# A change to a kernel

A Trainium2 kernel in Tile for eight cores. Each change is traced through the code before it is run; then its result is given, and at the end why.

## The inputs

From the reference program:

~~~python
kernel_name = 'mk_xattn_seq_d2_seqx_r2_ea539b'
~~~

The reference program's inputs, by name, type and shape, before any split over the cores:

~~~text
x: bfloat16 [4, 1024, 512]
ctx_768: bfloat16 [4, 1024, 384]
L0_xattn_Wq: bfloat16 [512, 1024]
L0_xattn_Wk: bfloat16 [384, 1024]
L0_xattn_Wv: bfloat16 [384, 1024]
L0_xattn_Wo: bfloat16 [1024, 512]
L0_xattn_bo: bfloat16 [512]
L0_xattn_gamma: bfloat16 [512]
L0_xattn_beta: bfloat16 [512]
L1_xattn_norm_w: bfloat16 [512]
L1_xattn_wq: bfloat16 [512, 512]
L1_xattn_wkv: bfloat16 [384, 1024]
L1_xattn_wout: bfloat16 [512, 512]
~~~

## The kernel

This version passes the check below.

~~~python
import ml_dtypes
import numpy as np
from collections import deque
from contextlib import ExitStack
from concourse import bass, mybir
from concourse.libnrt import PhysicalAddress, logical_to_physical_core_id
from concourse.kernels.custom_comms.operand import get_peer_info
F32 = mybir.dt.float32
BF = mybir.dt.bfloat16
ALU = mybir.AluOpType
ACTF = mybir.ActivationFunctionType
AX = mybir.AxisListType
ET = mybir.EngineType
P = 128
SHIFT = 30.0
RMIN, RMAX = 1e-36, 1e30
GROUPS = [list(range(8))]
def input_shard_spec():
    return {
        "x": (("core_a", "core_b"), "hbm", None),
        "ctx_768": (("core_a", "core_b"), "hbm", None),
    }
def _rope_tables():
    inv_freq = 1.0 / 10000.0 ** (np.arange(0, 32, 2, dtype=np.float32) / 32)
    t = np.arange(1024, dtype=np.float32)
    fr = np.einsum("i,j->ij", t, inv_freq).astype(np.float32)
    c, s = np.cos(fr), np.sin(fr)
    return np.ascontiguousarray(np.concatenate([c, c, -s, s], axis=-1).astype(ml_dtypes.bfloat16))
def _phys(arm, rank):
    base = arm.logical - arm.logical % 8
    phys = logical_to_physical_core_id(base + rank, arm.node_id_4)
    return PhysicalAddress.from_phys(phys, node_id=arm.node_id_4)
def _peer(arm, sender, rank):
    return get_peer_info(sender, _phys(arm, rank))
def kernel(tc, ins, outs):
    nc = tc.nc
    out = outs[0]
    pid = nc.sync.partition_id()
    half = pid % 2
    x_d = ins["x"].rearrange("a t d -> (a t) d")
    ctx_d = ins["ctx_768"].rearrange("a t d -> (a t) d")
    rope = nc.inline_tensor(_rope_tables(), name="rope_tab")
    ident_d = nc.inline_tensor(np.eye(128).astype(ml_dtypes.bfloat16), name="ident_tab")
    with ExitStack() as es:
        sb = es.enter_context(tc.tile_pool(name="sb", bufs=1))
        wk2 = es.enter_context(tc.tile_pool(name="wk2", bufs=2))
        pP = es.enter_context(tc.tile_pool(name="pP", bufs=6))
        psS = es.enter_context(tc.psum_pool(name="psS", bufs=3))
        psA = es.enter_context(tc.psum_pool(name="psA", bufs=1))
        psM = es.enter_context(tc.psum_pool(name="psM", bufs=1))
        mhalf = sb.tile([P, 16], F32, name="mhalf")
        nc.gpsimd.memset(mhalf[:], -0.5)
        ident = sb.tile([P, P], BF, name="ident")
        gb = sb.tile([P, 8], F32, name="gb")
        gam, bet = gb[:, 0:4], gb[:, 4:8]
        nw = sb.tile([P, 4], F32, name="nw")
        bo = sb.tile([P, 512], BF, name="bo")
        x_sb = sb.tile([P, 4, 512], BF, name="x_sb")
        ctx_sb = sb.tile([P, 4, 384], BF, name="ctx_sb")
        wk_sb = sb.tile([P, 3, 1024], BF, name="wk_sb")
        wq_sb = sb.tile([P, 4, 1024], BF, name="wq_sb", tag="wq")
        wv_sb = sb.tile([P, 3, 1024], BF, name="wv_sb")
        wo_sb = sb.tile([P, 8, 512], BF, name="wo_sb")
        w1q_sb = sb.tile([P, 4, 512], BF, name="w1q_sb")
        w1kv_sb = sb.tile([P, 3, 1024], BF, name="w1kv_sb")
        w1o_sb = sb.tile([P, 4, 512], BF, name="w1o_sb")
        rtab = sb.tile([P, 4, 4, 16], BF, name="rtab")
        x_r = x_d[:, :].rearrange("(n p) d -> p n d", p=P)
        ctx_r = ctx_d[:, :].rearrange("(n p) d -> p n d", p=P)
        wk_r = ins["L0_xattn_Wk"].rearrange("(k p) n -> p k n", p=P)
        wq_r = ins["L0_xattn_Wq"].rearrange("(k p) n -> p k n", p=P)
        wv_r = ins["L0_xattn_Wv"].rearrange("(k p) n -> p k n", p=P)
        small = sb.tile([P, 12], BF, name="small")
        nc.sync.dma_start(x_sb[:, 0:2, :], x_r[:, 0:2, :])
        nc.scalar.dma_start(ident[:], ident_d[:, :])
        nc.scalar.dma_start(ctx_sb[:], ctx_r)
        with nc.allow_non_contiguous_dma(reason="small"):
            nc.sync.dma_start(small[:, 0:4], ins["L0_xattn_gamma"].rearrange("(k p) -> p k", p=P))
            nc.sync.dma_start(small[:, 4:8], ins["L0_xattn_beta"].rearrange("(k p) -> p k", p=P))
        nc.sync.dma_start(wk_sb[:, :, 0:256], wk_r[:, :, 0:256])
        nc.scalar.dma_start(wq_sb[:, :, 0:256], wq_r[:, :, 0:256])
        nc.sync.dma_start(wv_sb[:, :, 0:512], wv_r[:, :, 0:512])
        nc.sync.dma_start(wk_sb[:, :, 256:1024], wk_r[:, :, 256:1024])
        nc.sync.dma_start(wq_sb[:, :, 256:1024], wq_r[:, :, 256:1024])
        nc.sync.dma_start(x_sb[:, 2:4, :], x_r[:, 2:4, :])
        nc.sync.dma_start(wv_sb[:, :, 512:1024], wv_r[:, :, 512:1024])
        with nc.allow_non_contiguous_dma(reason="small"):
            nc.sync.dma_start(small[:, 8:12], ins["L1_xattn_norm_w"].rearrange("(k p) -> p k", p=P))
        nc.sync.dma_start(bo[:], ins["L0_xattn_bo"].rearrange("(o n) -> o n", o=1).broadcast_to([P, 512]))
        nc.sync.dma_start(rtab[:].rearrange("p n a b -> p n (a b)"),
                          rope[bass.ds(half * 512, 512), :].rearrange("(n p) c -> p n c", p=P))
        nc.sync.dma_start(w1kv_sb[:], ins["L1_xattn_wkv"].rearrange("(k p) n -> p k n", p=P))
        nc.sync.dma_start(wo_sb[:], ins["L0_xattn_Wo"].rearrange("(k p) n -> p k n", p=P))
        nc.sync.dma_start(w1q_sb[:], ins["L1_xattn_wq"].rearrange("(k p) n -> p k n", p=P))
        nc.sync.dma_start(w1o_sb[:], ins["L1_xattn_wout"].rearrange("(k p) n -> p k n", p=P))
        KN, VN = 4 * 512, 4 * 8 * 65
        ctxT = sb.tile([P, 3, 512], BF, name="ctxT")
        hT = sb.tile([P, 4, 512], BF, name="hT", tag="hT")
        KVo = [sb.tile([P, KN + VN], BF, name=f"KVo{g}") for g in range(2)]
        KVr = [sb.tile([P, KN + VN], BF, name=f"KVr{g}") for g in range(2)]
        QT = sb.tile([P, 8, 512], BF, name="QT")
        part = [sb.tile([P, 8, 260], F32, name="part0", tag="part"), sb.tile([P, 4, 260], F32, name="part1")]
        cur = {}
        def alloc_o():
            cur["O"] = sb.tile([P, 4, 1024], BF, name="O", tag="O")
            cur["OT"] = sb.tile([P, 8, 512], BF, name="OT", tag="OT")
        alloc_o()
        x1 = sb.tile([P, 4, 512], F32, name="x1")
        K1N, V1N = 4 * 512, 4 * 16 * 33
        KV1o = sb.tile([P, K1N + V1N], BF, name="KV1o")
        KV1r = sb.tile([P, K1N + V1N], BF, name="KV1r")
        Q1T = sb.tile([P, 4, 4, 128], BF, name="Q1T")
        q1n = sb.tile([P, 4, 512], BF, name="q1n")
        k1n = sb.tile([P, 4, 512], BF, name="k1n", tag="k1n")
        rec = sb.tile([P, 128], F32, name="rec")
        R0 = rec[:, 0:64].rearrange("p (h q) -> p h q", q=4)
        R1 = rec[:, 64:128].rearrange("p (q h) -> p q h", q=4)
        okm = sb.tile([P, 128], BF, name="okm")
        ok = sb.tile([P, 2], F32, name="ok")
        okb = sb.tile([P, 2], BF, name="okb")
        okall = sb.tile([P, 8, 2], BF, name="okall")
        okc = sb.tile([P, 1], BF, name="okc")
        ones = sb.tile([P, 1], BF, name="ones")
        nc.vector.memset(ones[:], 1.0)
        count = sb.tile([1, 1], mybir.dt.int32, name="count")
        def kt_ap(t, g, p4):
            return t[g][:, p4 * 512:(p4 + 1) * 512]
        def v_ap(t, g):
            return t[g][:, KN:KN + VN].rearrange("p (k h d) -> p k h d", k=4, d=65)
        def v1_ap(t):
            return t[:, K1N:K1N + V1N].rearrange("p (k h d) -> p k h d", k=4, d=33)
        for g in range(2):
            nc.vector.memset(v_ap(KVo, g)[:, :, :, 64:65], 1.0)
        nc.vector.memset(v1_ap(KV1o)[:, :, :, 32:33], 1.0)
        def ring(name, shape, dt):
            return psS.tile(shape, dt, name=name, tag="S")
        def mbank(name, shape, dt):
            return psM.tile(shape, dt, name=name, tag="M")
        def ecopy(eng, dst, src):
            if eng == "a":
                nc.scalar.copy(dst, src)
            else:
                nc.vector.tensor_copy(dst, src)
        st = sb.tile([P, 4, 6], F32, name="st")
        mv = sb.tile([P, 4, 2], F32, name="mv")
        rstd = sb.tile([P, 4], F32, name="rstd")
        xh = sb.tile([P, 4, 512], BF, name="xh", tag="xh")
        def ln_stats(b):
            for n in (2 * b, 2 * b + 1):
                nc.vector.bn_stats(st[:, n, :], x_sb[:, n, :])
                nc.vector.bn_aggr(mv[:, n, :], st[:, n, :])
            sl = slice(2 * b, 2 * b + 2)
            nc.vector.tensor_scalar(rstd[:, sl], mv[:, sl, 1], 1e-5, None, ALU.add)
            nc.gpsimd.tensor_tensor(rstd[:, sl], rstd[:, sl], mhalf[:, 0:2], ALU.pow)
        def ln_apply(b):
            for n in (2 * b, 2 * b + 1):
                nc.vector.tensor_scalar(xh[:, n, :], x_sb[:, n, :], mv[:, n, 0:1], rstd[:, n:n + 1],
                                        ALU.subtract, ALU.mult)
        man = tc.manual_schedule(engines={ET.PE, ET.Activation, ET.DVE, ET.Pool})
        man.__enter__()
        warm = sb.tile([P, 512], BF, name="warm", tag="raw0")
        nc.vector.memset(warm[:], 0.0)
        wps = ring("warm", [P, 512], F32)
        for _ in range(9):
            nc.tensor.matmul(wps[:], lhsT=warm[:, 0:P], rhs=warm[:], start=True, stop=True)
        ln_stats(0)
        ln_apply(0)
        nc.gpsimd.tensor_copy(gb[:], small[:, 0:8])
        def t_ctx():
            pa = ring("tp", [P, 1024], BF)
            pb = ring("tp", [P, 512], BF)
            for k in range(3):
                for n in range(4):
                    t, c = (pa, k * 4 + n) if k < 2 else (pb, n)
                    nc.tensor.transpose(t[:, c * P:(c + 1) * P], ctx_sb[:, n, k * P:(k + 1) * P], ident[:])
            nc.scalar.copy(ctxT[:, 0:2, :].rearrange("p k c -> p (k c)"), pa[:])
            nc.scalar.copy(ctxT[:, 2, :], pb[:])
        def h_evac(b, k, src, e):
            o = hT[:, k, b * 256:(b + 1) * 256]
            if e == "a":
                nc.scalar.activation(o, src, ACTF.Identity, bias=bet[:, k:k + 1], scale=gam[:, k:k + 1])
            else:
                nc.vector.tensor_scalar(o, src, gam[:, k:k + 1], bet[:, k:k + 1], ALU.mult, ALU.add)
        def t_h0():
            ps = [ring("tp", [P, 512], BF) for _ in range(2)]
            for n in range(2):
                for k in range(4):
                    nc.tensor.transpose(ps[k % 2][:, (k // 2) * 256 + n * P:(k // 2) * 256 + (n + 1) * P],
                                        xh[:, n, k * P:(k + 1) * P], ident[:])
            for k in range(4):
                h_evac(0, k, ps[k % 2][:, (k // 2) * 256:(k // 2 + 1) * 256], "va"[k % 2])
        def t_h1():
            ps = mbank("tp", [P, 1024], BF)
            for k in range(4):
                for n in range(2):
                    nc.tensor.transpose(ps[:, (k * 2 + n) * P:(k * 2 + n + 1) * P],
                                        xh[:, 2 + n, k * P:(k + 1) * P], ident[:])
            for k in range(4):
                h_evac(1, k, ps[:, k * 256:(k + 1) * 256], "va"[k % 2])
            yield 0
        def q_proj(b, p0, np_, e, al=mbank):
            ps = al("qp", [P, np_, 256], F32)
            for i in range(np_):
                p = p0 + i
                for k in range(4):
                    nc.tensor.matmul(ps[:, i, :], lhsT=wq_sb[:, k, p * P:(p + 1) * P],
                                     rhs=hT[:, k, b * 256:(b + 1) * 256], start=(k == 0), stop=(k == 3))
                if i < np_ - 1:
                    yield 1
            ecopy(e, QT[:, p0:p0 + np_, b * 256:(b + 1) * 256], ps[:])
            yield 0
        def k_proj(p0, np_, e, al=mbank):
            ps = al("kp", [P, np_, 512], F32)
            for i in range(np_):
                p = p0 + i
                for k in range(3):
                    nc.tensor.matmul(ps[:, i, :], lhsT=wk_sb[:, k, p * P:(p + 1) * P],
                                     rhs=ctxT[:, k, :], start=(k == 0), stop=(k == 2))
                if i < np_ - 1:
                    yield 1
            o = (p0 % 4) * 512
            ecopy(e, KVo[p0 // 4][:, o:o + 512 * np_], ps[:].rearrange("p a c -> p (a c)"))
            yield 0
        def v_proj(kt0, g, e):
            ps = ring("vp", [P, 2, 512], F32)
            for i in range(2):
                kt = kt0 + i
                for k in range(3):
                    nc.tensor.matmul(ps[:, i, :], lhsT=ctxT[:, k, kt * P:(kt + 1) * P],
                                     rhs=wv_sb[:, k, g * 512:(g + 1) * 512], start=(k == 0), stop=(k == 2))
            ecopy(e, v_ap(KVo, g)[:, kt0:kt0 + 2, :, 0:64], ps[:].rearrange("p a (h d) -> p a h d", d=64))
            yield 0
        def ot_tr(b, g, al=mbank):
            ps = al("otp", [P, 4, 256], BF)
            for i in range(4):
                p = 4 * g + i
                for n in range(2):
                    nc.tensor.transpose(ps[:, i, n * P:(n + 1) * P], cur["O"][:, 2 * b + n, p * P:(p + 1) * P], ident[:])
            nc.vector.tensor_copy(cur["OT"][:, 4 * g:4 * g + 4, b * 256:(b + 1) * 256], ps[:])
            yield 0
        rst = sb.tile([P, 4, 6], F32, name="rst")
        rmv = sb.tile([P, 4, 2], F32, name="rmv")
        rr = sb.tile([P, 4], F32, name="rr")
        xn = sb.tile([P, 4, 512], BF, name="xn", tag="xh")
        xnT = sb.tile([P, 4, 512], BF, name="xnT")
        def wo_proj(q):
            ps = mbank("wo", [P, 512], F32)
            for p in range(8):
                nc.tensor.matmul(ps[:], lhsT=cur["OT"][:, p, q * P:(q + 1) * P], rhs=wo_sb[:, p, :],
                                 start=(p == 0), stop=(p == 7))
                if p % 2 and p < 7:
                    yield 1
            nc.vector.scalar_tensor_tensor(x1[:, q, :], ps[:], 0.125, x1[:, q, :], ALU.mult, ALU.add)
            def post():
                nc.vector.bn_stats(rst[:, q, :], x1[:, q, :])
                nc.vector.bn_aggr(rmv[:, q, :], rst[:, q, :])
                yield 1
                nc.vector.scalar_tensor_tensor(rr[:, q:q + 1], rmv[:, q, 0:1], rmv[:, q, 0:1], rmv[:, q, 1:2],
                                               ALU.mult, ALU.add)
                nc.vector.tensor_scalar(rr[:, q:q + 1], rr[:, q:q + 1], 1e-5, None, ALU.add)
                nc.gpsimd.tensor_tensor(rr[:, q:q + 1], rr[:, q:q + 1], mhalf[:, 0:1], ALU.pow)
                nc.gpsimd.tensor_scalar(xn[:, q, :], x1[:, q, :], rr[:, q:q + 1], 0.0, ALU.mult, ALU.add)
                yield 2
            vq.appendleft([0, post(), ("xn", q)])
            yield 0
        def xn_tr(q, al=mbank):
            ps = al("tp", [P, 512], BF)
            for k in range(4):
                nc.tensor.transpose(ps[:, k * P:(k + 1) * P], xn[:, q, k * P:(k + 1) * P], ident[:])
            nc.vector.tensor_copy(xnT[:, :, q * P:(q + 1) * P], ps[:].rearrange("p (k c) -> p k c", k=4))
            yield 0
        done = set()
        vq = deque()
        def rope_norm(raw, tab, dst, qscale, eng, gap, wait):
            t1 = wk2.tile([P, 512], BF, name="t1", tag="t1")
            t2 = wk2.tile([P, 512], BF, name="t2", tag="t2")
            ss = wk2.tile([P, 16], F32, name="ss", tag="ss")
            rnb = wk2.tile([P, 16], BF, name="rnb", tag="rnb")
            r4 = raw[:].rearrange("p (h a d) -> p h a d", a=2, d=16)
            o4 = t2[:].rearrange("p (h a d) -> p h a d", a=2, d=16)
            cosb = tab[:, 0:2, :].rearrange("p a d -> p (a d)").unsqueeze(1).broadcast_to([P, 16, 32])
            nsb = tab[:, 2, :].unsqueeze(1).broadcast_to([P, 16, 16])
            psb = tab[:, 3, :].unsqueeze(1).broadcast_to([P, 16, 16])
            eng.tensor_tensor(t1[:].rearrange("p (h d) -> p h d", d=32),
                              raw[:].rearrange("p (h d) -> p h d", d=32), cosb, ALU.mult)
            nc.vector.tensor_tensor(o4[:, :, 0, :], r4[:, :, 1, :], nsb, ALU.mult)
            nc.vector.tensor_tensor(o4[:, :, 1, :], r4[:, :, 0, :], psb, ALU.mult)
            yield gap
            nc.vector.tensor_tensor(t1[:], t1[:], t2[:], ALU.add)
            nc.vector.tensor_tensor(t2[:], t1[:], t1[:], ALU.mult)
            yield 1
            nc.vector.tensor_reduce(ss[:], t2[:].rearrange("p (h d) -> p h d", d=32), AX.X, ALU.add)
            nc.vector.tensor_scalar(ss[:], ss[:], 1e-24, qscale, ALU.max, ALU.mult)
            nc.gpsimd.tensor_tensor(rnb[:], ss[:], mhalf[:], ALU.pow)
            nc.gpsimd.tensor_tensor(dst.rearrange("p (h d) -> p h d", d=32), t1[:].rearrange("p (h d) -> p h d", d=32),
                                    rnb[:].unsqueeze(2).broadcast_to([P, 16, 32]), ALU.mult)
            yield wait
        def k1_proj(kt, e):
            ps = ring("k1p", [P, 512], F32)
            for k in range(3):
                nc.tensor.matmul(ps[:], lhsT=ctxT[:, k, kt * P:(kt + 1) * P], rhs=w1kv_sb[:, k, 0:512],
                                 start=(k == 0), stop=(k == 2))
            kv = wk2.tile([P, 512], BF, name="raw", tag="raw")
            ecopy(e, kv[:], ps[:])
            vq.append([0, rope_norm(kv, rtab[:, kt], k1n[:, kt, :], 1.0, nc.gpsimd, 2, 5), ("k1", kt)])
            yield 0
        def v1_proj(kt, e):
            ps = ring("v1p", [P, 512], F32)
            for k in range(3):
                nc.tensor.matmul(ps[:], lhsT=ctxT[:, k, kt * P:(kt + 1) * P], rhs=w1kv_sb[:, k, 512:1024],
                                 start=(k == 0), stop=(k == 2))
            ecopy(e, v1_ap(KV1o)[:, kt, :, 0:32], ps[:].rearrange("p (h d) -> p h d", d=32))
            yield 0
        def k1_tr(kt):
            ps = mbank("k1t", [P, 4, P], BF)
            for t in range(4):
                nc.tensor.transpose(ps[:, t, :], k1n[:, kt, t * P:(t + 1) * P], ident[:])
            nc.vector.tensor_copy(KV1o[:, 0:K1N].rearrange("p (t c) -> p t c", t=4)[:, :, kt * P:(kt + 1) * P], ps[:])
            yield 0
        def q1_proj(q):
            ps = mbank("q1p", [P, 512], F32)
            for k in range(4):
                nc.tensor.matmul(ps[:], lhsT=xnT[:, k, q * P:(q + 1) * P], rhs=w1q_sb[:, k, :],
                                 start=(k == 0), stop=(k == 3))
                if k == 1:
                    yield 1
            raw = wk2.tile([P, 512], BF, name="raw", tag="raw")
            nc.vector.tensor_copy(raw[:], ps[:])
            vq.appendleft([0, rope_norm(raw, rtab[:, q], q1n[:, q, :], 1.0 / 32.0, nc.vector, 1, 4), ("q1", q)])
            yield 0
        def q1_tr(q, al=mbank):
            ps = al("q1tp", [P, 4, 128], BF)
            for t in range(4):
                nc.tensor.transpose(ps[:, t, :], q1n[:, q, t * P:(t + 1) * P], ident[:])
            nc.vector.tensor_copy(Q1T[:, q], ps[:])
            yield 0
        O1 = sb.tile([P, 4, 512], BF, name="O1", tag="k1n")
        O1T = sb.tile([P, 4, 512], BF, name="O1T")
        yb = sb.tile([P, 4, 512], BF, name="yb")
        evs = {}
        def o1_tr(q, al=mbank):
            ps = al("o1t", [P, 512], BF)
            for k in range(4):
                nc.tensor.transpose(ps[:, k * P:(k + 1) * P], O1[:, q, k * P:(k + 1) * P], ident[:])
            nc.vector.tensor_copy(O1T[:, :, q * P:(q + 1) * P], ps[:].rearrange("p (k c) -> p k c", k=4))
            yield 0
        def w1o_proj(q):
            ps = mbank("w1o", [P, 512], F32)
            for k in range(4):
                nc.tensor.matmul(ps[:], lhsT=O1T[:, k, q * P:(q + 1) * P], rhs=w1o_sb[:, k, :],
                                 start=(k == 0), stop=(k == 3))
                if k == 1:
                    yield 1
            nc.vector.tensor_tensor(yb[:, q, :], ps[:], x1[:, q, :], ALU.add)
            yield 0
        def check(c, i):
            nc.vector.tensor_scalar(okm[:, c], rec[:, c], RMIN, None, ALU.is_ge)
            nc.vector.scalar_tensor_tensor(okm[:, c], rec[:, c], RMAX, okm[:, c], ALU.is_le, ALU.mult)
            nc.vector.tensor_reduce(ok[:, i:i + 1], okm[:, c], AX.X, ALU.min)
        def share_flags():
            nc.vector.tensor_tensor(okb[:], ok[:, 0:1].broadcast_to([P, 2]), ok[:, 1:2].broadcast_to([P, 2]), ALU.min)
            with tc.collective(replica_groups=GROUPS, shared_outs=[okall[:]], sems=1, stream="flags") as cc:
                inc = cc.remote_dma_broadcast_einops(okall[:], okb[:], remote_sem=cc.sems[0], repeat="R p f -> S p R f")
                cc.wait_inc(cc.sems[0], inc, acquire=[okall[:]])
        def count_flags():
            nc.vector.tensor_reduce(okc[:], okall[:].rearrange("p r f -> p (r f)"), AX.X, ALU.min)
            ps = psA.tile([1, 1], F32, name="cnt", tag="acc")
            nc.tensor.matmul(ps[:], lhsT=okc[:], rhs=ones[:], start=True, stop=True)
            nc.vector.tensor_copy(count[:], ps[:])
        last = {}
        def last_part(u, tr):
            for k in (2 * u, 2 * u + 1):
                nc.tensor.transpose(tr[:, (k % 2) * P:(k % 2 + 1) * P], O1[:, 3, k * P:(k + 1) * P], ident[:])
            nc.vector.tensor_copy(O1T[:, 2 * u:2 * u + 2, 384:512], tr[:].rearrange("p (k c) -> p k c", k=2))
        def last_mm(u, c):
            for k in (2 * u, 2 * u + 1):
                nc.tensor.matmul(last["ps"][:, c], lhsT=O1T[:, k, 384:512], rhs=w1o_sb[:, k, c],
                                 start=(u == 0 and k == 0 and c.start == 0), stop=(k == 3), skip_group_check=True)
        halves = slice(0, 256), slice(256, 512)
        def last_head():
            last_part(0, ring("o1t", [P, 256], BF))
            last["ps"] = mbank("w1o", [P, 512], F32)
            last_mm(0, slice(0, 512))
        def last_tail():
            last_part(1, ring("o1t", [P, 256], BF))
            check(slice(112, 128), 1)
            share_flags()
            for c in halves:
                last_mm(1, c)
                nc.vector.tensor_tensor(yb[:, 3, c], last["ps"][:, c], x1[:, 3, c], ALU.add)
            send_out(3, halves)
        o5 = out.rearrange("b (h n p) d -> (b h) n p d", h=2, p=P)
        evs = {}
        def out_buf(q):
            evs[q] = sb.tile([P, 7, 512], BF, name=f"ev{q}", tag=("wq", "part", "OT", "O")[q])
        def send_out(q, parts=(slice(0, 512),), name="out"):
            out_buf(q)
            ev = evs[q]
            with tc.collective(replica_groups=GROUPS, shared_outs=[ev[:, :, c] for c in parts], sems=len(parts),
                               stream=f"{name}{q}") as cc:
                for arm in tc.SwitchCoreId([ET.Pool, ET.SP], n=128):
                    r = arm.logical % 8
                    pr = _peer(arm, arm.pa, 0) if r else None
                    if not r:
                        cc.wait_entry_barrier(synchronizes=[])
                        inc = sum(bin(_peer(arm, _phys(arm, k), 0).peer_dma_mask).count("1") for k in range(1, 8))
                    for c, sem in zip(parts, cc.sems):
                        if r:
                            cc.remote_dma(ev[:, r - 1, c], yb[:, q, c], remote_sem=sem, pid=pr.peer_pid,
                                          routing_id=pr.peer_routing_id, dma_engine_mask=pr.peer_dma_mask)
                        else:
                            nc.sync.dma_start(o5[0, q, :, c], yb[:, q, c])
                            cc.wait_inc(sem, inc, acquire=[ev[:, :, c]])
                            nc.sync.dma_start(o5[1:8, q, :, c].rearrange("r p d -> p r d"), ev[:, :, c])
        def pair_send(pieces, name):
            with tc.collective(replica_groups=GROUPS, shared_outs=[d[:] for d, _ in pieces],
                               sems=len(pieces), stream=name) as cc:
                for arm in tc.SwitchCoreId([ET.Pool], n=128):
                    pr = _peer(arm, arm.pa, (arm.logical % 8) ^ 1)
                    for (d, s), sem in zip(pieces, cc.sems):
                        cc.remote_dma(d[:], s[:], remote_sem=sem, pid=pr.peer_pid, routing_id=pr.peer_routing_id,
                                      dma_engine_mask=pr.peer_dma_mask)
                        cc.wait_inc(sem, bin(pr.peer_dma_mask).count("1"), acquire=[d[:]])
        def send_kv(g):
            pair_send([(KVr[g], KVo[g])], f"kv{g}")
        def send_kv1():
            pair_send([(KV1r, KV1o)], "l1")
        chunks = []
        keys = {"A": range(2), "B": range(2, 4), "C": range(4), "D": range(8)}
        for c in ("A00 A01 A02 A03 A04 A10 A05 A11 A06 A12 A07 A13 B00 B01 B02 B03 B04 B05 B06 B07 B10 B11 B12 B13 "
                  "C14 C15 C16 C17 D00 D01 D10 D11 D20 D21 D30 D31").split():
            chunks.extend((c[0], int(c[1]), int(c[2]), k) for k in keys[c[0]])
        n = len(chunks)
        ends = {i for i in range(n) if i + 1 == n or chunks[i][:3] != chunks[i + 1][:3]}
        st_S, st_P, acc = {}, {}, {}
        def src0(kt):
            return (KVo, kt) if kt < 4 else (KVr, kt - 4)
        def src1(kt):
            return (KV1o, kt) if kt < 4 else (KV1r, kt - 4)
        def S(i):
            kind, b, u, kk = chunks[i]
            s = psS.tile([P, 2, 512], F32, name="S", tag="S")
            for j in range(2):
                T, kt = src0(2 * kk + j)
                for h in range(2):
                    r = slice(64 * h, 64 * h + 64)
                    nc.tensor.matmul(s[:, h, j * 256:(j + 1) * 256],
                                     lhsT=kt_ap(T, u // 4, u % 4)[r, kt * P:(kt + 1) * P],
                                     rhs=QT[r, u, b * 256:(b + 1) * 256], start=True, stop=True,
                                     skip_group_check=True)
            st_S[i] = s
        def S1(i):
            _, b, u, kk = chunks[i]
            s = [psS.tile([P, 2, 512], F32, name="S", tag="S") for _ in range(2)]
            for j in range(2):
                T, kt = src1(kk + j)
                for tt in range(2):
                    c = (2 * u + tt) * 512 + kt * P
                    o = j * 256 + tt * P
                    for g in range(4):
                        r = slice(32 * g, 32 * g + 32)
                        nc.tensor.matmul(s[g // 2][:, g % 2, o:o + P], lhsT=T[r, c:c + P], rhs=Q1T[r, b, 2 * u + tt, :],
                                         start=True, stop=True, skip_group_check=True)
            st_S[i], st_S[i + 1] = s
        def E(i):
            kind = chunks[i][0]
            pt = pP.tile([P, 2, 512], BF, name="Pt", tag="Pt")
            nc.scalar.activation(pt[:], st_S.pop(i)[:], ACTF.Exp, bias=(0.0 if kind == "D" else -SHIFT))
            st_P[i] = pt
        def A(i):
            kind, b, u, kk = chunks[i]
            pt = st_P.pop(i)
            if kind != "D":
                first, last = kk == (2 if kind == "B" else 0), kk == (1 if kind == "A" else 3)
                if first:
                    acc[0] = psA.tile([P, 512], F32, name="acc", tag="acc")
                a = acc[0]
                for j in range(2):
                    T, kt = src0(2 * kk + j)
                    for h in range(2):
                        for q in range(2):
                            o = (h * 2 + q) * 65
                            nc.tensor.matmul(a[:, o:o + 65],
                                             lhsT=pt[:, h, j * 256 + q * P:j * 256 + (q + 1) * P],
                                             rhs=v_ap(T, u // 4)[:, kt, 2 * (u % 4) + h, :],
                                             start=(first and j == 0 and h == 0 and q == 0),
                                             stop=(last and j == 1), skip_group_check=True)
                if last:
                    if kind == "A":
                        nc.vector.tensor_copy(part[b][:, u, :], a[:, 0:260])
                        return
                    t = a
                    if kind == "B":
                        t = wk2.tile([P, 260], F32, name="tot", tag="tot")
                        nc.vector.tensor_tensor(t[:], a[:, 0:260], part[b][:, u, :], ALU.add)
                    tv = t[:, 0:260].rearrange("p (h q d) -> p h q d", h=2, d=65)
                    rc = R0[:, 2 * u:2 * u + 2, 2 * b:2 * b + 2]
                    nc.vector.reciprocal(rc, tv[:, :, :, 64])
                    nc.vector.tensor_tensor(
                        cur["O"][:, 2 * b:2 * b + 2, u * P:(u + 1) * P].rearrange("p q (h d) -> p h q d", h=2),
                        tv[:, :, :, 0:64], rc.unsqueeze(3).broadcast_to([P, 2, 2, 64]), ALU.mult)
            else:
                if kk == 0:
                    acc[0] = psA.tile([P, 512], F32, name="acc", tag="acc")
                a = acc[0]
                for j in range(2):
                    T, kt = src1(kk - kk % 2 + j)
                    for tt in range(2):
                        for h in range(2):
                            i, c = 4 * tt + 2 * (kk % 2) + h, j * 256 + tt * P
                            nc.tensor.matmul(a[:, i * 33:(i + 1) * 33], lhsT=pt[:, h, c:c + P],
                                             rhs=v1_ap(T)[:, kt, 8 * u + i, :],
                                             start=(kk == 0 and j + tt + h == 0), stop=(kk >= 6 and j == 1),
                                             skip_group_check=True)
                if kk == 7:
                    tv = a[:, 0:264].rearrange("p (h d) -> p h d", d=33)
                    rc = R1[:, b, 8 * u:8 * u + 8]
                    nc.vector.reciprocal(rc, tv[:, :, 32])
                    nc.vector.tensor_tensor(
                        O1[:, b, u * 256:(u + 1) * 256].rearrange("p (h d) -> p h d", d=32),
                        tv[:, :, 0:32], rc.unsqueeze(2).broadcast_to([P, 8, 32]), ALU.mult)
        def run(g):
            if g is not None:
                for _ in g:
                    pass
        def x1_init(q):
            nc.gpsimd.tensor_tensor(x1[:, q, :], x_sb[:, q, :], bo[:], ALU.add)
        def w1q_scale(k):
            nc.gpsimd.tensor_scalar(w1q_sb[:, k, :], w1q_sb[:, k, :], nw[:, k:k + 1], 0.0, ALU.mult, ALU.add)
        def nw_cast():
            nc.gpsimd.tensor_copy(nw[:], small[:, 8:12])
        slots = {}
        def at(slot, fn, *a, step=0, q=1):
            slots.setdefault(slot, []).append((fn, a, step, q))
        at(0, v_proj, 2, 0, "a", q=0)
        at(0, k_proj, 2, 1, "v")
        at(0, q_proj, 0, 2, 2, "v", ring, q=0)
        at(1, ln_stats, 1)
        at(1, nw_cast)
        at(2, k_proj, 3, 1, "v")
        at(3, q_proj, 0, 4, 2, "a", ring, q=0)
        at(3, ln_apply, 1)
        at(3, k_proj, 4, 1, "v")
        at(3, send_kv, 0)
        at(4, t_h1)
        at(6, q_proj, 1, 0, 2, "a", ring, q=0)
        at(6, k_proj, 5, 1, "v")
        at(7, v_proj, 0, 1, "a", q=0)
        at(8, v_proj, 2, 1, "a", q=0)
        at(9, q_proj, 1, 2, 2, "a", ring, q=0)
        at(10, k_proj, 6, 1, "v")
        at(11, q_proj, 0, 6, 2, "a", ring, q=0)
        at(13, k_proj, 7, 1, "v")
        at(14, send_kv, 1)
        at(15, k1_proj, 0, "v", q=0)
        at(17, v1_proj, 0, "a", q=0)
        at(20, k1_proj, 1, "v", q=0)
        at(22, v1_proj, 1, "a", q=0)
        at(24, k1_proj, 2, "v", q=0)
        at(26, k1_tr, 0)
        at(27, v1_proj, 2, "a", q=0)
        at(29, k1_proj, 3, "v", q=0)
        at(31, v1_proj, 3, "a", q=0)
        at(32, k1_tr, 1)
        at(35, ot_tr, 0, 0)
        at(37, q_proj, 1, 4, 2, "a", ring, q=0)
        at(39, k1_tr, 2)
        at(41, ot_tr, 0, 1)
        at(42, wo_proj, 0, step=1)
        at(46, k1_tr, 3)
        at(46, send_kv1)
        at(48, q_proj, 1, 6, 2, "a", ring, q=0)
        at(51, xn_tr, 0)
        at(52, q1_proj, 0, step=1)
        at(54, wo_proj, 1, step=1)
        at(61, q1_tr, 0)
        at(62, ot_tr, 1, 0)
        at(64, xn_tr, 1)
        at(65, ot_tr, 1, 1)
        at(67, q1_proj, 1, step=1)
        at(71, wo_proj, 2, step=1)
        at(77, q1_tr, 1)
        at(80, xn_tr, 2)
        at(81, q1_proj, 2, step=1)
        at(83, o1_tr, 0)
        at(84, wo_proj, 3, step=1)
        at(88, w1o_proj, 0, step=1)
        at(90, send_out, 0)
        at(92, q1_tr, 2)
        at(94, xn_tr, 3)
        at(95, q1_proj, 3, step=1)
        at(98, o1_tr, 1)
        at(100, w1o_proj, 1, step=2)
        at(103, send_out, 1)
        at(106, q1_tr, 3)
        at(113, o1_tr, 2)
        at(115, w1o_proj, 2, step=2)
        at(118, send_out, 2)
        at(119, check, slice(0, 112), 0)
        at(121, last_head)
        for i in range(4):
            at(8 + i, x1_init, i)
            at(13 + i, w1q_scale, i)
        needs = {k1_tr: "k1", q1_tr: "q1", xn_tr: "xn"}
        queues = deque(), deque()
        def bg(slot):
            for fn, a, step, q in slots.pop(slot, ()):
                queues[q].append([fn, a, step, slot])
            for run_q in queues:
                while run_q and run_q[0][3] <= slot:
                    it = run_q[0]
                    if it[0] in needs and (needs[it[0]], it[1][0]) not in done:
                        break
                    if it[0] is not None:
                        it[1], it[0] = it[0](*it[1]), None
                    while it[1] is not None and next(it[1], 0):
                        if it[2]:
                            it[3] = slot + it[2]
                            break
                    else:
                        run_q.popleft()
            j = slot + 1
            if slot % 2 == 0 and j in ends:
                return
            for job in list(vq):
                if job[0] <= slot:
                    w = next(job[1], 0)
                    if w:
                        job[0] = slot + w
                        break
                    vq.remove(job)
                    done.add(job[2])
        def exact_head(lhsT, ks, vs, d, o):
            s = ring("xs", [P, 1024], F32)
            for i, k in enumerate(ks):
                nc.tensor.matmul(s[:, i * 512:(i + 1) * 512], lhsT=lhsT, rhs=k, start=True, stop=True)
            nmx = wk2.tile([P, 1], F32, name="nmx", tag="nmx")
            den = wk2.tile([P, 1], F32, name="den", tag="den")
            nc.vector.tensor_reduce(nmx[:], s[:], AX.X, ALU.max, negate=True)
            pe = pP.tile([P, 1024], BF, name="pe", tag="Pt")
            nc.scalar.activation(pe[:], s[:], ACTF.Exp, bias=nmx[:], accum_out=den[:])
            nc.vector.reciprocal(den[:], den[:])
            tp = ring("xt", [P, 1024], BF)
            for k in range(8):
                nc.tensor.transpose(tp[:, k * P:(k + 1) * P], pe[:, k * P:(k + 1) * P], ident[:])
            pt = pP.tile([P, 1024], BF, name="pet", tag="Pt")
            nc.vector.tensor_copy(pt[:], tp[:])
            a = psA.tile([P, 64], F32, name="xa", tag="acc")
            for k in range(8):
                nc.tensor.matmul(a[:, 0:d], lhsT=pt[:, k * P:(k + 1) * P], rhs=vs[k], start=(k == 0), stop=(k == 7))
            nc.vector.tensor_scalar(o, a[:, 0:d], den[:], None, ALU.mult)
        def exact():
            def flush():
                while vq:
                    job = vq.popleft()
                    for _ in job[1]:
                        pass
            alloc_o()
            for q in range(4):
                nc.vector.tensor_tensor(x1[:, q, :], x_sb[:, q, :], bo[:], ALU.add)
                for h in range(16):
                    u, r = h // 2, slice(64 * (h % 2), 64 * (h % 2) + 64)
                    exact_head(QT[r, u, q * P:(q + 1) * P], [kt_ap(T, u // 4, u % 4)[r, :] for T in (KVo, KVr)],
                               [v_ap(T, u // 4)[:, k, h % 8, 0:64] for T in (KVo, KVr) for k in range(4)], 64,
                               cur["O"][:, q, h * 64:(h + 1) * 64])
            for b in range(2):
                for g in range(2):
                    run(ot_tr(b, g))
            for q in range(4):
                run(wo_proj(q))
                flush()
                run(xn_tr(q))
                run(q1_proj(q))
                flush()
                run(q1_tr(q))
                for h in range(16):
                    t, r = h // 4, slice(32 * (h % 4), 32 * (h % 4) + 32)
                    exact_head(Q1T[r, q, t, :], [T[r, t * 512:(t + 1) * 512] for T in (KV1o, KV1r)],
                               [v1_ap(T)[:, k, h, 0:32] for T in (KV1o, KV1r) for k in range(4)], 32,
                               O1[:, q, h * 32:(h + 1) * 32])
                run(o1_tr(q))
                run(w1o_proj(q))
            for q in range(4):
                send_out(q, name="exact")
        t_ctx()
        t_h0()
        run(k_proj(0, 1, "a"))
        run(q_proj(0, 0, 1, "v", ring))
        S(0)
        E(0)
        S(1)
        E(1)
        run(k_proj(1, 1, "a"))
        run(q_proj(0, 1, 1, "v", ring))
        run(v_proj(0, 0, "v"))
        nper = n // 2
        for m in range(nper):
            j = 2 * m + 2
            if j < n and chunks[j][0] == "D":
                S1(j)
                E(j)
                E(j + 1)
            elif j < n:
                for j in (j, j + 1):
                    S(j)
                    E(j)
            bg(2 * m)
            for j in (2 * m, 2 * m + 1):
                A(j)
            bg(2 * m + 1)
        assert not slots and not any(queues) and not vq
        last_tail()
        count_flags()
        with tc.If(nc.values_load(count[0:1, 0:1], min_val=0, max_val=P) < P):
            exact()
        man.__exit__(None, None, None)
~~~

## The check

Each version is built for the chip and then run in the instruction-level simulator with its race detector on. The run must end, and the outputs must be finite and agree with the reference within bounds. A version can fail by a data race, a semaphore race, a deadlock, NaN or inf, wrong values, a read of memory that it has not written, or a refusal by the build. The simulator fills memory that was never written with NaN and refuses most reads of bytes that still belong to an earlier tile. Tile gives a tile its slot at its first write; tiles of one tag take their slots in the order in which the code first writes them, while other ready work may be reordered; a deadlock over slots is found when the kernel is built.

## Change 1, to the kernel above

~~~diff
--- before.py
+++ after.py
@@ -260,7 +260,7 @@
                 nc.vector.tensor_scalar(rr[:, q:q + 1], rr[:, q:q + 1], 1e-5, None, ALU.add)
                 nc.gpsimd.tensor_tensor(rr[:, q:q + 1], rr[:, q:q + 1], mhalf[:, 0:1], ALU.pow)
                 nc.gpsimd.tensor_scalar(xn[:, q, :], x1[:, q, :], rr[:, q:q + 1], 0.0, ALU.mult, ALU.add)
-                yield 2
+                yield -2
             vq.appendleft([0, post(), ("xn", q)])
             yield 0
         def xn_tr(q, al=mbank):
@@ -294,7 +294,7 @@
             nc.gpsimd.tensor_tensor(rnb[:], ss[:], mhalf[:], ALU.pow)
             nc.gpsimd.tensor_tensor(dst.rearrange("p (h d) -> p h d", d=32), t1[:].rearrange("p (h d) -> p h d", d=32),
                                     rnb[:].unsqueeze(2).broadcast_to([P, 16, 32]), ALU.mult)
-            yield wait
+            yield -wait
         def k1_proj(kt, e):
             ps = ring("k1p", [P, 512], F32)
             for k in range(3):
@@ -311,8 +311,8 @@
                                  start=(k == 0), stop=(k == 2))
             ecopy(e, v1_ap(KV1o)[:, kt, :, 0:32], ps[:].rearrange("p (h d) -> p h d", d=32))
             yield 0
-        def k1_tr(kt):
-            ps = mbank("k1t", [P, 4, P], BF)
+        def k1_tr(kt, al=ring):
+            ps = al("k1t", [P, 4, P], BF)
             for t in range(4):
                 nc.tensor.transpose(ps[:, t, :], k1n[:, kt, t * P:(t + 1) * P], ident[:])
             nc.vector.tensor_copy(KV1o[:, 0:K1N].rearrange("p (t c) -> p t c", t=4)[:, :, kt * P:(kt + 1) * P], ps[:])
@@ -427,7 +427,7 @@
             pair_send([(KV1r, KV1o)], "l1")
         chunks = []
         keys = {"A": range(2), "B": range(2, 4), "C": range(4), "D": range(8)}
-        for c in ("A00 A01 A02 A03 A04 A10 A05 A11 A06 A12 A07 A13 B00 B01 B02 B03 B04 B05 B06 B07 B10 B11 B12 B13 "
+        for c in ("A00 A01 A02 A03 A04 A05 A10 A06 A11 A07 A12 A13 B00 B01 B02 B03 B04 B05 B06 B07 B10 B11 B12 B13 "
                   "C14 C15 C16 C17 D00 D01 D10 D11 D20 D21 D30 D31").split():
             chunks.extend((c[0], int(c[1]), int(c[2]), k) for k in keys[c[0]])
         n = len(chunks)
@@ -473,7 +473,8 @@
             if kind != "D":
                 first, last = kk == (2 if kind == "B" else 0), kk == (1 if kind == "A" else 3)
                 if first:
-                    acc[0] = psA.tile([P, 512], F32, name="acc", tag="acc")
+                    acc[0] = (mbank("acc", [P, 512], F32) if kind == "B" and b == 0 and u % 2 else
+                              psA.tile([P, 512], F32, name="acc", tag="acc"))
                 a = acc[0]
                 for j in range(2):
                     T, kt = src0(2 * kk + j)
@@ -496,7 +497,7 @@
                     tv = t[:, 0:260].rearrange("p (h q d) -> p h q d", h=2, d=65)
                     rc = R0[:, 2 * u:2 * u + 2, 2 * b:2 * b + 2]
                     nc.vector.reciprocal(rc, tv[:, :, :, 64])
-                    nc.vector.tensor_tensor(
+                    (nc.gpsimd if kind == "B" else nc.vector).tensor_tensor(
                         cur["O"][:, 2 * b:2 * b + 2, u * P:(u + 1) * P].rearrange("p q (h d) -> p h q d", h=2),
                         tv[:, :, :, 0:64], rc.unsqueeze(3).broadcast_to([P, 2, 2, 64]), ALU.mult)
             else:
@@ -538,64 +539,64 @@
         at(1, ln_stats, 1)
         at(1, nw_cast)
         at(2, k_proj, 3, 1, "v")
-        at(3, q_proj, 0, 4, 2, "a", ring, q=0)
+        at(3, q_proj, 0, 4, 2, "v", ring, q=0)
         at(3, ln_apply, 1)
         at(3, k_proj, 4, 1, "v")
         at(3, send_kv, 0)
-        at(4, t_h1)
-        at(6, q_proj, 1, 0, 2, "a", ring, q=0)
+        at(5, v_proj, 0, 1, "a", q=0)
+        at(5, t_h1)
         at(6, k_proj, 5, 1, "v")
-        at(7, v_proj, 0, 1, "a", q=0)
-        at(8, v_proj, 2, 1, "a", q=0)
-        at(9, q_proj, 1, 2, 2, "a", ring, q=0)
-        at(10, k_proj, 6, 1, "v")
-        at(11, q_proj, 0, 6, 2, "a", ring, q=0)
-        at(13, k_proj, 7, 1, "v")
-        at(14, send_kv, 1)
+        at(7, v_proj, 2, 1, "a", q=0)
+        at(8, q_proj, 1, 0, 2, "v", ring, q=0)
+        at(9, k_proj, 6, 1, "v")
+        at(10, q_proj, 0, 6, 2, "v", ring, q=0)
+        at(12, k_proj, 7, 1, "v")
+        at(13, send_kv, 1)
+        at(14, q_proj, 1, 2, 2, "a", ring, q=0)
         at(15, k1_proj, 0, "v", q=0)
         at(17, v1_proj, 0, "a", q=0)
-        at(20, k1_proj, 1, "v", q=0)
-        at(22, v1_proj, 1, "a", q=0)
-        at(24, k1_proj, 2, "v", q=0)
-        at(26, k1_tr, 0)
+        at(19, k1_proj, 1, "v", q=0)
+        at(21, v1_proj, 1, "a", q=0)
+        at(23, k1_proj, 2, "v", q=0)
+        at(25, k1_tr, 0, q=0)
         at(27, v1_proj, 2, "a", q=0)
         at(29, k1_proj, 3, "v", q=0)
-        at(31, v1_proj, 3, "a", q=0)
-        at(32, k1_tr, 1)
-        at(35, ot_tr, 0, 0)
+        at(31, k1_tr, 1, q=0)
+        at(33, v1_proj, 3, "a", q=0)
+        at(35, ot_tr, 0, 0, ring, q=0)
         at(37, q_proj, 1, 4, 2, "a", ring, q=0)
-        at(39, k1_tr, 2)
+        at(39, k1_tr, 2, q=0)
         at(41, ot_tr, 0, 1)
         at(42, wo_proj, 0, step=1)
-        at(46, k1_tr, 3)
+        at(45, k1_tr, 3, q=0)
         at(46, send_kv1)
         at(48, q_proj, 1, 6, 2, "a", ring, q=0)
-        at(51, xn_tr, 0)
-        at(52, q1_proj, 0, step=1)
-        at(54, wo_proj, 1, step=1)
+        at(50, xn_tr, 0)
+        at(51, q1_proj, 0, step=1)
+        at(55, wo_proj, 1, step=1)
         at(61, q1_tr, 0)
-        at(62, ot_tr, 1, 0)
-        at(64, xn_tr, 1)
-        at(65, ot_tr, 1, 1)
-        at(67, q1_proj, 1, step=1)
-        at(71, wo_proj, 2, step=1)
+        at(63, ot_tr, 1, 0)
+        at(65, xn_tr, 1)
+        at(66, q1_proj, 1, step=1)
+        at(70, ot_tr, 1, 1)
+        at(72, wo_proj, 2, step=1)
         at(77, q1_tr, 1)
         at(80, xn_tr, 2)
-        at(81, q1_proj, 2, step=1)
-        at(83, o1_tr, 0)
-        at(84, wo_proj, 3, step=1)
-        at(88, w1o_proj, 0, step=1)
-        at(90, send_out, 0)
+        at(82, q1_proj, 2, step=1)
+        at(85, o1_tr, 0)
+        at(87, wo_proj, 3, step=1)
         at(92, q1_tr, 2)
-        at(94, xn_tr, 3)
-        at(95, q1_proj, 3, step=1)
-        at(98, o1_tr, 1)
-        at(100, w1o_proj, 1, step=2)
-        at(103, send_out, 1)
-        at(106, q1_tr, 3)
+        at(95, xn_tr, 3)
+        at(96, q1_proj, 3, step=1)
+        at(99, w1o_proj, 0, step=1)
+        at(101, send_out, 0)
+        at(102, o1_tr, 1)
+        at(104, w1o_proj, 1, step=1)
+        at(106, send_out, 1)
+        at(107, q1_tr, 3)
         at(113, o1_tr, 2)
-        at(115, w1o_proj, 2, step=2)
-        at(118, send_out, 2)
+        at(115, w1o_proj, 2, step=1)
+        at(117, send_out, 2)
         at(119, check, slice(0, 112), 0)
         at(121, last_head)
         for i in range(4):
@@ -619,17 +620,19 @@
                             break
                     else:
                         run_q.popleft()
-            j = slot + 1
-            if slot % 2 == 0 and j in ends:
-                return
             for job in list(vq):
-                if job[0] <= slot:
-                    w = next(job[1], 0)
-                    if w:
-                        job[0] = slot + w
-                        break
+                if job[1] is None and job[0] <= slot:
                     vq.remove(job)
                     done.add(job[2])
+            if slot % 2 == 0 and slot + 1 in ends:
+                return
+            for job in vq:
+                if job[1] is not None and job[0] <= slot:
+                    w = next(job[1])
+                    job[0] = slot + abs(w)
+                    if w < 0:
+                        job[1] = None
+                    break
         def exact_head(lhsT, ks, vs, d, o):
             s = ring("xs", [P, 1024], F32)
             for i, k in enumerate(ks):
@@ -692,7 +695,7 @@
         E(1)
         run(k_proj(1, 1, "a"))
         run(q_proj(0, 1, 1, "v", ring))
-        run(v_proj(0, 0, "v"))
+        run(v_proj(0, 0, "a"))
         nper = n // 2
         for m in range(nper):
             j = 2 * m + 2
~~~

### Trace

1. Hunks in order.
- `post` ends in `yield -2` and `rope_norm` in `yield -wait`: the values given to `vq`.
- `k1_tr` takes `al=ring`: its PSUM tile moves from tag "M" (1 slot) to tag "S" (3 slots of 2 banks).
- Chunk list: A05 moves ahead of A10, A06 ahead of A11, A07 ahead of A12.
- `A`: for B chunks with b=0 and odd u, `acc` comes from `mbank` (tag "M") instead of psA.
- `A`: for kind B the final multiply into `cur["O"]` runs on Pool.
- Slot table: times, evacuation engines and queues of most jobs.
- `bg`: finished `vq` jobs are retired before the early return; live jobs are stepped after it.
- The initial `v_proj(0, 0)` evacuates on ACT.

2. Generator protocol. Can `next(job[1])` without a default raise StopIteration? `post` yields 1, -2; `rope_norm` yields gap, 1, -wait. The negative value sets `job[1] = None`, and the stepping loop requires `job[1] is not None`, so no generator is advanced past its last yield. The retiring loop walks `list(vq)`; the stepping loop removes nothing and breaks after one step. `flush` in `exact` iterates `job[1]`, where a None would fail, but `assert ... not vq` stands before `exact`, and jobs made there are drained directly. The protocol is sound if `vq` is empty at the end (steps 6 and 7).

3. First chunks. S(j), S(j+1) for even j are traced before `bg(j-2)`; A(j), A(j+1) after `bg(j)`. The new indices are A00 0, A01 2, A02 4, A03 6, A04 8, A05 10, A10 12, A06 14, A11 16, A07 18, A12 20, A13 22.
- A02 needs K2 and Q2 by slot 1: both slot 0. A03 needs K3 by slot 3: slot 2.
- A04 needs K4, Q4 by slot 5: slot 3. V group 1 is needed by slot 8: slots 5 and 7.
- A05 needs K5, Q5 by slot 7: slots 6 and 3.
- A10 needs Q(1,0) by slot 9: slot 8, after `t_h1` at 5, after `ln_apply(1)` at 3.
- A06 needs K6, Q6 by slot 11: slots 9 and 10. A07 needs K7 by slot 15: slot 12.
- A12 needs Q(1,2) by slot 17: slot 14.
- A00 reads V group 0: kt 0,1 from the initial call, kt 2,3 from slot 0.
Every read has an earlier writer.

4. Exchanges. `send_kv(0)` at 3 reads K0..K3 (last at slot 2) and V group 0 (slot 0). `send_kv(1)` at 13 reads K4..K7 (last at 12) and V group 1 (last at 7). The column of ones was set by `memset`. B chunks begin at 24, after both. `send_kv1` at 46 needs `k1_tr(3)`, slot 45, and `v1_proj(3)`, slot 33. Both are written first.

5. `acc` in "M". Does another tile hold that one slot when A allocates it, with its release traced later? B01, B03, B05, B07 are chunks 26/27, 30/31, 34/35, 38/39. Both chunks of a pair go through `for j in (2 * m, 2 * m + 1): A(j)` with no `bg` between, so the tile is allocated, filled and read by the `tot` add within one iteration. Other "M" users up to slot 39 are `k_proj` with `np_=1` and `t_h1`, which finish in one call. The first that spans slots is `wo_proj(0)` at 42. `k1_tr` and `ot_tr(0,0)`, which run in this window, use `ring`. The shape is 2 KiB, one bank, as before; psS 6 + psA 1 + psM 1 = 8 banks. The first matmul still carries start for its own bank. No cycle.

6. `vq` while A and B run. Every odd index below 48 is in `ends`, so stepping happens only in odd slots.
- k1 0: steps at 15, 17, 19; retired at 24. `k1_tr(0)` at 25 passes its `needs`.
- k1 1 (raw at 19): steps 21, 23, 25; retired at 30; `k1_tr(1)` at 31.
- k1 2 (raw at 23): steps 27, 29, 31; retired at 36; `k1_tr(2)` at 39.
- k1 3 (raw at 29): steps 33, 35, 37; retired at 42; `k1_tr(3)` at 45.
Could "raw" with two slots block? The third raw is written at 23; the first was read at 15, the second at 21. The fourth at 29 follows the third's read at 27. "t1" and "t2" never have more than two users open.

7. Later slots.
- `ot_tr(0,0)` at 35 reads O from B00..B03, last A at 31; `ot_tr(0,1)` at 41 follows A(39).
- `wo_proj(0)` 42 to 45; xn 0 steps 45, 47, retired 49; `xn_tr(0)` 50; `q1_proj(0)` 51, 52; rope 52, 53, 55, retired 59; `q1_tr(0)` 61. S1(64) is traced before `bg(62)`: in time by one slot.
- `wo_proj(1)` 55 to 58; xn 1 at 59, 60, retired 62, where the early return now comes after retiring; `xn_tr(1)` 65.
- `q1_proj(1)` 66, 67; rope 67, 68, 69, retired 73; `q1_tr(1)` 77, S1(80) before `bg(78)`.
- `ot_tr(1,1)` at 70 follows C17's A(63). `wo_proj(2)` 72 to 75; xn 2 retired 78; `xn_tr(2)` 80.
- `q1_proj(2)` 82, 83; retired 89; `q1_tr(2)` 92, S1(96) before `bg(94)`. `wo_proj(3)` 87 to 90; xn 3 retired 93; `xn_tr(3)` 95.
- `q1_proj(3)` 96, 97; retired 103; `q1_tr(3)` 107, S1(112) before `bg(110)`.
- `o1_tr` 85, 102, 113 follow A(79), A(95), A(111). `w1o_proj` ends at 100, 105, 116, each before its `send_out` at 101, 106, 117.
- `check` at 119 reads columns 0..111, complete at A(111); `last_head` at 121 reads O1 of D30, written at A(119).
Multi-slot "M" holders all sit in queue 1 in order, so none overlaps. Queues and `vq` are empty at 127, and the assertion holds.

8. Pool multiply. Does it touch PSUM, which the Trainium skill's PSUM page forbids for GpSimd? `kind == "B"` also sets `t` to the `tot` tile of wk2, so `tv` is SBUF; `rc` lies in `rec` and the output in O, both SBUF. Kind C, whose `t` is `a` in PSUM, stays on `nc.vector`. The operands have three free dims, as on Vector; this kernel already gives Pool mixed dtypes and broadcasts. `rc` comes from a DVE `reciprocal`, a tracked dependency. Each core works on its own partitions.

9. Pool order. B13's multiply follows `send_kv1` (slot 46) and its wait on the peer. The peer's send depends on its K1 and V1 work, not on B13, so no cross-core cycle forms. Delayed `send_out` calls keep their order; ev0, ev1, ev2 reuse "wq", "part", "OT", last read at slot 48, A(39) and slot 90, before their sends.

10. Weighing. No fault was found. The riskiest new access is `mbank("acc", ...)` in a one-slot tag; it closes on the adjacent A pair and on `at(42, wo_proj, 0, step=1)` falling after chunk 39. Next is the Pool multiply, closed by `t` being `tot` for kind B. The forecast is a pass.

Verdict before the run: it passes the check (chance of passing: 90 in 100).

### Result

The version passed the check.

## Why change 1 passed

A near version read memory that it had not written, or went out of bounds:

~~~text
concourse.bass_interp.WorkerFailure: Worker process crashed during simulation: 1 (exit code 1), 2 (exit code 1), 3 (exit code 1), 4 (exit code 1), 5 (exit code 1), 6 (exit code 1), 7 (exit code 1), 8 (exit code 1)
Worker 1 raised RuntimeError: Attempt to read data for sbuf tensor Q1T_164 (id: 36) accessed memory that's uninitialized
(The other workers' errors are in this exception's `raised`, and on stderr.)
~~~

From that version to this one:

~~~diff
--- before.py
+++ after.py
@@ -261,5 +261,5 @@
                 nc.gpsimd.tensor_tensor(rr[:, q:q + 1], rr[:, q:q + 1], mhalf[:, 0:1], ALU.pow)
                 nc.gpsimd.tensor_scalar(xn[:, q, :], x1[:, q, :], rr[:, q:q + 1], 0.0, ALU.mult, ALU.add)
-                yield 2
+                yield -2
             vq.appendleft([0, post(), ("xn", q)])
             yield 0
@@ -295,5 +295,5 @@
             nc.gpsimd.tensor_tensor(dst.rearrange("p (h d) -> p h d", d=32), t1[:].rearrange("p (h d) -> p h d", d=32),
                                     rnb[:].unsqueeze(2).broadcast_to([P, 16, 32]), ALU.mult)
-            yield wait
+            yield -wait
         def k1_proj(kt, e):
             ps = ring("k1p", [P, 512], F32)
@@ -572,11 +572,11 @@
         at(46, send_kv1)
         at(48, q_proj, 1, 6, 2, "a", ring, q=0)
-        at(51, xn_tr, 0)
-        at(52, q1_proj, 0, step=1)
+        at(50, xn_tr, 0)
+        at(51, q1_proj, 0, step=1)
         at(55, wo_proj, 1, step=1)
         at(61, q1_tr, 0)
         at(63, ot_tr, 1, 0)
         at(65, xn_tr, 1)
-        at(67, q1_proj, 1, step=1)
+        at(66, q1_proj, 1, step=1)
         at(70, ot_tr, 1, 1)
         at(72, wo_proj, 2, step=1)
@@ -621,15 +621,17 @@
                     else:
                         run_q.popleft()
-            j = slot + 1
-            if slot % 2 == 0 and j in ends:
-                return
             for job in list(vq):
-                if job[0] <= slot:
-                    w = next(job[1], 0)
-                    if w:
-                        job[0] = slot + w
-                        break
+                if job[1] is None and job[0] <= slot:
                     vq.remove(job)
                     done.add(job[2])
+            if slot % 2 == 0 and slot + 1 in ends:
+                return
+            for job in vq:
+                if job[1] is not None and job[0] <= slot:
+                    w = next(job[1])
+                    job[0] = slot + abs(w)
+                    if w < 0:
+                        job[1] = None
+                    break
         def exact_head(lhsT, ks, vs, d, o):
             s = ring("xs", [P, 1024], F32)
~~~

The tightest place is `q1_tr(0)`. `S1(64)` is traced before `bg(62)`, so `Q1T` must be filled by slot 61, and `q1_tr` waits for ("q1", 0) in `done`, tested before `vq` is served. The rule comes from the code.

In this version the rope job steps at 52, 53 and 55, then falls due at 59. The loop `if job[1] is None and job[0] <= slot` retires it there before `post` of `wo_proj(1)` takes that slot's single step.

The near version served both kinds in one loop with `break`. Its rope job steps at 53, 55, 56 and falls due at 60. `post`, put in front by `appendleft` at 58, steps at 59 and 60 and breaks both times. Retirement slips to 61, after the queue test; `q1_tr(0)` runs in `bg(62)`, after `S1(64)` read `Q1T`. That matches the message's uninitialized `Q1T_164`.

By count (not run), the slot shift alone would not save it: a rope job due at 59 still meets `post` at 59 and 60. The separate retiring loop alone, with the old slots, would retire at 60. The kernel before the change was protected by `at(54, wo_proj, 1, step=1)`: its `post` stepped at 57 and 59, leaving 60 free.

On a chip. No chip run of this version is shown, and a pass in the simulator leaves that open.

The trace in hindsight. Step 7 decided it: its rope times 52, 53, 55, retirement at 59, and "in time by one slot" recount correctly, as do its later slots. Step 9 is false in "its wait on the peer" if that means the arrival: `cc.wait_inc` in `pair_send` has no block_collective, so it only declares a count and holds no engine; Pool does not stand there, and later accesses to `KV1r` wait. The absence of a cycle stands. Step 10 ranked the "M" tile riskiest, whereas the near version broke on the one-slot margin of step 7. The pass settles the doubts about the "M" tile and the Pool multiply in the simulator only.

To carry over. When a traced scheduler lets one background job step per slot, recount when each finished job is retired, including slots taken by a job put in front of it, and compare that with the slot where the gated producer must be traced before its first reader.
